# A change to a kernel

A Trainium2 kernel in raw Bass. Each change is traced through the code before it is run; then its result is given, and at the end why.

## The inputs

The reference program's inputs, by name, type and shape:

~~~text
x: float32 [12500, 256]
src: int32 [212500]
dst: int32 [212500]
edge_attr_64: float32 [212500, 64]
L0_gnn_W_message: float32 [320, 256]
L0_gnn_mlp_W0: float32 [256, 256]
L0_gnn_mlp_b0: float32 [256]
L0_gnn_mlp_W1: float32 [256, 256]
L0_gnn_mlp_b1: float32 [256]
L0_gnn_mlp_W2: float32 [256, 256]
L0_gnn_mlp_b2: float32 [256]
L0_gnn_ln_aggr_scale: float32 [256]
L0_gnn_ln_aggr_bias: float32 [256]
L0_gnn_ln_out_scale: float32 [256]
L0_gnn_ln_out_bias: float32 [256]
~~~

## The kernel

This version passes the check below. Parts that the changes do not touch are left out, as marked.

~~~python
import numpy as np
import concourse.bass as bass
from concourse import mybir
from contextlib import ExitStack
F32 = mybir.dt.float32
BF16 = mybir.dt.bfloat16
I32 = mybir.dt.int32
U8 = mybir.dt.uint8
ALU = mybir.AluOpType
ACT = mybir.ActivationFunctionType
AX = mybir.AxisListType
P = 128
D = 256
DE = 64
F = D + DE
GT = 1664
G = 8
RG = 8
OG = 4
PT = 2
BY_ROW = 32
SP_EACH = 6
ROW = 4 * D
XS = 5
IN_RING = 4
AT_ONCE = 6
EG = 3
RAW_EG = 2
AHEAD = 2
SPLIT = 3
LAG = 5
BY_SLOT = 4
COPY_ROUNDS = 4
COPIED = (1, 3, 5)
ACT_FIRST = 11
ACT_ROWS = 24
EPS_IN = 1e-5
EPS = 1e-6
def sizes(n_nodes, n_edges):
    nb = -(-n_nodes // P)
    per_load = max(k for k in range(1, 8) if nb % k == 0)
    return nb, (per_load, -(-n_edges // P)), -(-n_edges // (P * GT)) * GT
def build(nc, x, src, dst, edges, w_message, w_mlp, feature_params, row_params, out, NB, XB, T):
    NG = T // G
    RT = RG * G
    ROUNDS = NG // RG
    XB, real = XB
    ENDS = min(max(real - (NG - 1) * G, 1), G)
    NX = NB // XB
    RAWS = RG + RAW_EG
    FIRST = RG + EG
    LOOP = 3 * RG
    LOOPS = (NG - FIRST - 1) // LOOP
    MID = LOOPS * 3
    TAIL = NG - FIRST - MID * RG
    LATE = RG - TAIL
    SP_TILES = MID * RG // SP_EACH
    SP_FIRST = TAIL - 1
    def by_sp(h):
        return h % SP_EACH == SP_FIRST
    SP_AT = {h % RG: h for h in range(LOOP) if by_sp(h)}
    COPY_FROM = ROUNDS - COPY_ROUNDS
    ACT_TILES = COPY_ROUNDS * len(COPIED)
    ACT_VISITS = ACT_TILES * P // ACT_ROWS
    ACT_END = ACT_FIRST + ACT_VISITS
    def by_act(g):
        return g >= COPY_FROM * RG + AHEAD and (g - AHEAD) % RG in COPIED
    PAIRED = ROUNDS - 2 * BY_SLOT
    UNITS = []
    for n in range(NX):
        UNITS.append(("chunk", n))
        if n >= 3 and n % 2 == 1 and n < NX - 1:
            UNITS.append(("raw", sum(kind == "raw" for kind, _ in UNITS)))
    UNITS += [("raw", k) for k in range(sum(kind == "raw" for kind, _ in UNITS), RAWS)]
    EAGER = (1,)
    WIDE = max(XB, G)
    def buffer_of(n):
        return n if n < IN_RING else IN_RING + (n - IN_RING) % XS
    def use_of(n):
        return 1 if n < IN_RING else (n - IN_RING) // XS + 1
    USES = [sum(buffer_of(n) == s for n in range(NX)) for s in range(IN_RING + XS)]
    PAIRS = G // PT
    AT, VSEL, CLOSES, VISIT, W = G, G + 1, G + 2, G + 3, G + 4
    PARAMS = 16 * 5
    h_table = nc.dram_tensor("h_table", (NB * P, D), F32, kind="Internal").ap()
    dump = nc.dram_tensor("dump", (P, D), F32, kind="Internal").ap()
# ... lines 87 to 92 left out
    with ctx:
        def sb(name, shape, dt=F32):
            return ctx.enter_context(nc.sbuf_tensor(name, shape, dt))
        def bank(name, shape=(P, 512)):
            return ctx.enter_context(nc.psum_tensor(name, list(shape), F32))
        def sem(name):
            return ctx.enter_context(nc.semaphore(name))
# ... lines 100 to 102 left out
        E_, D_, C_, B_, A_ = range(LAG)
        def in_ring(first, n):
            return [ring[:, first + k, 0:D] for k in range(n)]
# ... lines 106 to 121 left out
        h_end, x_end, hb_end = xs[:, 2, 0:LAG, :], xs[:, 3, 0:LAG, :], xs[:, 4, 0:LAG, :]
        extra = xs_flat[:, 0:EG * G * F].rearrange("p (t f) -> p t f", f=F)
        EARLY = 3
        early_rows = xs_flat[0:1, EG * G * F:EG * G * F + EARLY * len(SP_AT) * P].bitcast(I32)
        late_rows = xs_flat[0:1, RAW_EG * G * F:RAW_EG * G * F + (LOOPS - EARLY) * len(SP_AT) * P].bitcast(I32)
        src_bytes = sb("src_bytes", [P, SP_TILES + ACT_TILES], I32)
        act_rows = xs_flat[:, 0:ACT_TILES * D].rearrange("p (t d) -> p t d", d=D)
        act_table = blk[0:1, 0:ACT_TILES * P].bitcast(I32)
        def staged(n):
            if n >= IN_RING:
                return xs[:, (n - IN_RING) % XS, :, :]
            first = (RG - IN_RING + n) * G * F
            return ring_flat[:, first:first + XB * D].rearrange("p (b d) -> p b d", d=D)
        def raw_tile(n, j):
            return ring[:, n * G + j, :] if n < RG else extra[:, (n - RG) * G + j, :]
# ... lines 137 to 155 left out
        whole_f = sb("whole_f", [1, 4])
        whole = sb("whole", [1, 4], I32)
        spans = sb("spans", [P, NG])
        widest = sb("widest", [P, 1])
# ... lines 160 to 187 left out
        ST = sb("ST", [P, 3, P])
# ... lines 189 to 211 left out
        st_bank, agg_bank, z_bank, y_bank, r_bank, row_bank = [
            bank(n) for n in ("st_bank", "agg_bank", "z_bank", "y_bank", "r_bank", "row_bank")]
        agg = agg_bank[:, 0:D]
        back = agg_bank[:, D:2 * D]
        zT = z_bank[:, 0:D]
        n_wrong_at = y_bank[:, D:D + 2]
        y = [z_bank[:, D:2 * D], y_bank[:, 0:D]]
        r = [r_bank[:, k * D:(k + 1) * D] for k in range(2)]
        agg_end = {B_: r_bank[:, 0:D], A_: acc_banks[:, 0, 0:D]}
        zT_end = {B_: acc_banks[:, 1, 0:D], A_: st_bank[:, 0:D]}
        y0_end = {B_: acc_banks[:, 1, D:2 * D], A_: st_bank[:, D:2 * D]}
        y1_end = {C_: y_bank[:, 0:D], B_: z_bank[:, D:2 * D], A_: acc_banks[:, 0, 0:D]}
        back_end = {E_: back, D_: agg, C_: acc_banks[:, 1, 0:D], B_: z_bank[:, 0:D], A_: st_bank[:, 0:D]}
        out_scale = row_bank[:, 0:D]
        out_bias = row_bank[:, D:2 * D]
        x_in = [sem(f"x_in{i}") for i in range(IN_RING + XS)]
        h_stored = [sem(f"h_stored{i}") for i in range(IN_RING + XS)]
        dst_in = sem("dst_in")
        last_in = sem("last_in")
        src_in = sem("src_in")
        raw_src_in = sem("raw_src_in")
        params_in = sem("params_in")
        iotas = sem("iotas")
        setup_step = sem("setup_step")
        lasts_ready = sem("lasts_ready")
        blocks_ready = sem("blocks_ready")
        dst_ready = sem("dst_ready")
        rel_ready = sem("rel_ready")
        wrong_ready = sem("wrong_ready")
        wrong_counted = sem("wrong_counted")
        x_stats_ready = sem("x_stats_ready")
        x_moments_ready = sem("x_moments_ready")
        x_std_ready = sem("x_std_ready")
        x_step = sem("x_step")
        x_norm_ready = sem("x_norm_ready")
        h_ready = sem("h_ready")
        w2_ready = sem("w2_ready")
        rows_ready = sem("rows_ready")
        tables = sem("tables")
        keys_ready = sem("keys_ready")
        raw_in = [sem(f"raw_in{k}") for k in range(RAWS)]
        raw_ready = sem("raw_ready")
        row_src_in = sem("row_src_in")
        src_shifted = sem("src_shifted")
        src_bytes_ready = sem("src_bytes_ready")
        rows_in = [sem(f"rows_in{c}") for c in range(2)]
        act_table_in = sem("act_table_in")
        early_table_in = sem("early_table_in")
        act_rows_in = sem("act_rows_in")
        gathered = [sem(f"gathered{q}") for q in range(RG * PAIRS)]
        slot_gathered = [raw_in[0:RG], x_in[0:RG]]
        slot_gathered_first = [[16 * G] * RG, [16 * n for n in USES[0:RG]]]
        edges_in = [sem(f"edges_in{k}") for k in range(RG)]
        extra_in = [sem(f"extra_in{q}") for q in range(PAIRS)]
        extra_edges_in = [sem(f"extra_edges_in{e}") for e in range(EG)]
        group_free = sem("group_free")
        onehots = sem("onehots")
        close_ready = sem("close_ready")
        h_in_in = sem("h_in_in")
        late_in = sem("late_in")
        block_closed = sem("block_closed")
        block_saved = sem("block_saved")
        st_done = sem("st_done")
        ST_ready = sem("ST_ready")
        agg_ready = sem("agg_ready")
        back_ready = sem("back_ready")
        moments_ready = sem("moments_ready")
        std_ready = sem("std_ready")
        z_ready = sem("z_ready")
        zT_done = sem("zT_done")
        u_in = sem("u_in")
        y_ready = [sem(f"y_ready{k}") for k in range(2)]
        r_ready = [sem(f"r_ready{k}") for k in range(2)]
        out_ready = sem("out_ready")
        out_stored = sem("out_stored")
        dve_step = sem("dve_step")
        rstd_ready = sem("rstd_ready")
        u2_ready = sem("u2_ready")
        STEPS = 10
        end_rows_in = sem("end_rows_in")
        end_rows_ready = sem("end_rows_ready")
        end_step = sem("end_step")
        end_v = sem("end_v")
        end_moments = sem("end_moments")
        end_std = sem("end_std")
        end_agg = sem("end_agg")
        end_z = sem("end_z")
        end_zT = sem("end_zT")
        end_uT = sem("end_uT")
        end_y0 = sem("end_y0")
        end_r0 = sem("end_r0")
        end_u1 = sem("end_u1")
        end_y1 = sem("end_y1")
        end_r1 = sem("end_r1")
        end_u2 = sem("end_u2")
        end_back = sem("end_back")
        end_out = sem("end_out")
        end_stored = sem("end_stored")
        engines = ExitStack()
        block = engines.enter_context(nc.Block())
        steer_flat = steer[:, :, :].rearrange("a g n -> a (g n)")
        def registers(eng, n):
            return [eng.alloc_register(f"number{i}_of_{n}") for i in range(n)]
        def numbers(eng, regs, table, start, *tops):
            eng.load(regs, table[0:1, bass.ds(start, len(regs))])
            return [eng.snap(r, min_val=0, max_val=tops[min(k, len(tops) - 1)]) for k, r in enumerate(regs)]
        def floored(eng, to, n):
            eng.reg_alu(to, n, 0, ALU.max)
            return eng.snap(to, min_val=0, max_val=NB - 1)
        @block.sync
        def _(sp):
            def load_x(n):
                sp.dma_start(staged(n), x_rows[:, n * XB:(n + 1) * XB, :]).then_inc(x_in[buffer_of(n)], 16)
            def load_edges(k, g, count):
                sp.wait_ge(group_free, count)
                sp.dma_start(ring[:, k * G:(k + 1) * G, D:F], edges[0, :, bass.ds(g * G, G), :]
                             ).then_inc(edges_in[k], 16)
            def load_extra_edges(e):
                sp.dma_start(extra[:, e * G:(e + 1) * G, D:F], edges[0, :, (RG + e) * G:(RG + e + 1) * G, :]
                             ).then_inc(extra_edges_in[e], 16)
            def load_src(semaphore, first, end):
                sp.dma_start(src_all[:, first:end, :].rearrange("p g j -> p (g j)"), src[0, :, first * G:end * G]
                             ).then_inc(semaphore, 16)
            def load_params():
                sp.dma_start(rows[:, :], row_params.partition_broadcast(P)).then_inc(params_in, 16)
                sp.dma_start(fp[:, :, :], feature_params).then_inc(params_in, 16)
                sp.dma_start(wl[:, :, :, :].rearrange("p l c n -> p (l c) n"),
                             w_mlp.rearrange("(k p) n -> p k n", p=P)).then_inc(params_in, 16)
                sp.dma_start(wm[:, 0:2, :], w_message[0:D, :].rearrange("(c p) n -> p c n", p=P)).then_inc(params_in, 16)
                sp.dma_start(wm[0:DE, 2, :], w_message[D:F, :]).then_inc(params_in, 16)
            load_src(raw_src_in, 0, RAWS)
            for n in range(3):
                load_x(n)
# ... lines 345 to 348 left out
            for n in range(NX):
# ... lines 350 to 356 left out
                if n == NX - 4:
                    load_src(src_in, RAWS, NG)
                if n in (NX - 3, NX - 2):
                    load_edges(n - NX + 3, n - NX + 3, n - NX + 4)
# ... lines 361 to 365 left out
            for s in range(IN_RING + XS):
                sp.wait_ge(h_stored[s], 16 * USES[s])
            for e in range(EG):
                load_extra_edges(e)
            sp.wait_ge(src_bytes_ready, 1)
            def copy_addresses(table, first, count):
                for n in range(count):
                    sp.dma_start(table[:, n * P:(n + 1) * P], src_bytes[:, first + n:first + n + 1],
                                 allow_slow_non_contiguous=True).then_inc(row_src_in, 16)
                sp.wait_ge(row_src_in, 16 * (first + count))
            copy_addresses(early_rows, 0, EARLY * len(SP_AT))
            row_regs = registers(nc.sync, BY_ROW)
            h_bytes = h_table.rearrange("r d -> (r d)").bitcast(U8)
            def load_rows(table, n, slot, landed, between):
                for c in range(P // BY_ROW):
                    nc.sync.load(row_regs, table[0:1, bass.ds(n * P + c * BY_ROW, BY_ROW)])
                    for q in range(BY_ROW):
                        at = bass.RuntimeValue.of_register_unchecked(row_regs[q], min_val=0, max_val=(NB * P - 1) * ROW)
                        lane_at = c * BY_ROW + q
                        sp.dma_start(ring[lane_at:lane_at + 1, slot, 0:D].bitcast(U8),
                                     h_bytes[bass.ds(at, ROW)].rearrange("(a n) -> a n", a=1)
                                     ).then_inc(landed, 16)
                    between(c)
            def middle_edges(o, h):
                g = o * LOOP + FIRST + h
                load_edges(h % RG, g, g + 1)
            def three_rounds(o, table, n):
                for q in range(len(SP_AT)):
                    h = q * SP_EACH + SP_FIRST
                    load_rows(table, n + q, h % RG * G + G - 1, rows_in[q % 2], lambda c: middle_edges(o, h + 1 + c))
                    for ahead in range(P // BY_ROW, SP_EACH):
                        middle_edges(o, h + 1 + ahead)
# ... lines 398 to 406 left out
            sp.dma_start(x_end, x_blocks[:, NB - LAG:NB, :]).then_inc(end_rows_in, 16)
            sp.wait_ge(tables, 1)
            passes = numbers(nc.sync, registers(nc.sync, 1), whole, 0, NB)[0]
            with nc.sync.If(passes > 1):
                with nc.sync.Fori(1, passes) as p:
# ... lines 412 to 420 left out
        def _(pool):
# ... lines 422 to 425 left out
            def gather(g, k, rows, semaphores, count=G, first=0):
                for j in range(first, count):
                    nc.gpsimd.indirect_dma_start(
                        out=ring[:, k * G + j, 0:D], out_offset=None, in_=rows,
                        in_offset=bass.IndirectOffsetOnAxis(ap=src_all[:, g, j:j + 1], axis=0),
                    ).then_inc(semaphores[j // PT], 16 * (1 + first) if j == first else 16)
            def gather_extra(e):
                staged_until = -1
                for j in range(e * G, (e + 1) * G):
                    s = ((j + 1) * F - 1) // (XB * D)
                    if s > staged_until:
                        pool.wait_ge(h_stored[IN_RING + s], 16 * USES[IN_RING + s])
                        staged_until = s
                    nc.gpsimd.indirect_dma_start(
                        out=extra[:, j, 0:D], out_offset=None, in_=x,
                        in_offset=bass.IndirectOffsetOnAxis(ap=src_all[:, RG + e, j % G:j % G + 1], axis=0),
                    ).then_inc(raw_in[RG + e], 16)
            def landed(k):
                return gathered[k * PAIRS:(k + 1) * PAIRS]
            pool.wait_ge(raw_src_in, 16)
            for k in range(RG):
                pool.wait_ge(group_free, k + 1)
                if k >= RG - IN_RING:
                    pool.wait_ge(h_stored[k - RG + IN_RING], 16)
                gather(k, k, x, [raw_in[k]] * PAIRS)
            for e in range(RAW_EG):
                gather_extra(e)
            pool.wait_ge(src_in, 16)
            for s in range(IN_RING + XS):
                pool.wait_ge(h_stored[s], 16 * USES[s])
            for g in range(RAWS, FIRST):
                for j in range(G):
                    nc.gpsimd.indirect_dma_start(
                        out=extra[:, (g - RG) * G + j, 0:D], out_offset=None, in_=h_table,
                        in_offset=bass.IndirectOffsetOnAxis(ap=src_all[:, g, j:j + 1], axis=0),
                    ).then_inc(extra_in[j // PT], 16)
            for g in range(FIRST, NG):
                k = (g - FIRST) % RG
                pool.wait_ge(group_free, g + 1 - (EG if g < FIRST + RG else 0))
                by_row = by_sp(g - FIRST) and g < NG - TAIL
                gather(g, k, h_table, landed(k), ENDS if g == NG - 1 else G - 1 if by_row else G,
                       1 if by_act(g) else 0)
            pool.wait_ge(tables, 1)
            passes = numbers(nc.gpsimd, registers(nc.gpsimd, 1), whole, 0, NB)[0]
            with nc.gpsimd.If(passes > 1):
                with nc.gpsimd.Fori(1, passes) as p:
                    for g in range(NG):
                        freed = nc.gpsimd.compute_val(p * NG + g + 1 + LATE)
                        pool.wait_ge(src_in, 16)
                        pool.wait_ge(group_free, freed)
                        k, late_round = g % RG, g // RG - PAIRED
                        gather(g, k, h_table, landed(k) if late_round < 0 else [slot_gathered[late_round // BY_SLOT][k]] * PAIRS)
                nc.gpsimd.nop()
        def acc_of(at):
            return acc_banks[:, bass.ds(at, 1), 0:F].rearrange("p a f -> p (a f)")
        def open_acc(at):
            return nc.tensor.matmul(acc_of(at), zero_w[:, :], zero_row[:, :], start=True, stop=True, skip_group_check=True)
        def layer_matmuls(layer, u, to):
            for c in range(2):
                for k in range(2):
                    mm = nc.tensor.matmul(to[:, c * P:(c + 1) * P], wl[:, layer, k, c * P:(c + 1) * P],
                                          u[:, k * P:(k + 1) * P], start=(k == 0), stop=(k == 1))
            return mm
        def transposed(z, to):
            for c in range(2):
                t = nc.tensor.transpose(to[:, c * P:(c + 1) * P], z[:, c * P:(c + 1) * P], ident[:, :])
            return t
        def aggregated(ST, to):
            for c in range(3):
                m = min(P, F - c * P)
                mm = nc.tensor.matmul(to, ST[0:m, c, :], wm[0:m, c, :], start=(c == 0), stop=(c == 2))
            return mm
        def last_layer(u, to):
            for k in range(2):
                mm = nc.tensor.matmul(to, u[:, k * P:(k + 1) * P], wl[:, 2, k, :], start=(k == 0), stop=(k == 1))
            return mm
        def sums_transposed():
            for c in range(3):
                m = min(P, F - c * P)
                t = nc.tensor.transpose(st_bank[0:m, c * P:(c + 1) * P], S_cur[:, c * P:c * P + m], ident[:, :])
            return t
# ... lines 507 to 569 left out
        def _(pe):
            pe.wait_ge(wrong_ready, 2)
            nc.tensor.matmul(n_wrong_at, ones[:, :], wrong[:, :], start=True, stop=True).then_inc(wrong_counted, 1)
            pe.wait_ge(tables, 1)
            whole_regs = registers(nc.tensor, 3)
            visit_reg, tail_reg = nc.tensor.alloc_register("visit"), nc.tensor.alloc_register("tail")
            passes, tail, tail_sel = numbers(nc.tensor, whole_regs, whole, 0, NB)
            tail = floored(nc.tensor, tail_reg, whole_regs[1])
            regs = registers(nc.tensor, W)
            for a in range(2):
                open_acc(a)
            def group(p, i, k, fetched, tiles=G):
                offset = {"raw": 0, "extra": RG, "middle": FIRST, "tail": FIRST + MID * RG, "later": 0, "later0": 0, "later1": 0}[fetched]
                g = i * (LOOP if fetched == "middle" else RG) + k + offset
                steered = numbers(nc.tensor, regs, steer_flat, g * W, *[1] * G, G - 1, 1, T)
                closes, visit = steered[CLOSES], floored(nc.tensor, visit_reg, regs[VISIT])
                hot = (k + offset) % OG * G
# ... lines 587 to 600 left out
                pe.wait_ge(onehots, p * NG + g + 1)
                raw = fetched in ("raw", "extra") and k + offset < RAWS
                if raw:
                    pe.wait_ge(raw_ready, k + offset + 1)
                def rows_of(j):
                    if raw:
                        return
                    if fetched == "extra":
                        if j % PT == 0:
                            pe.wait_ge(extra_in[j // PT], 16 * PT)
                        return
                    if fetched in ("later0", "later1"):
                        a = int(fetched[-1])
                        if j == 0:
                            pe.wait_ge(slot_gathered[a][slot], slot_gathered_first[a][slot] + ((p - 1) * BY_SLOT + i - PAIRED - a * BY_SLOT + 1) * (16 * G))
                        return
                    pair = slot * PAIRS + j // PT
                    last = j // PT == PAIRS - 1
                    if j == G - 1 and fetched == "middle" and by_sp(k):
                        n = k // SP_EACH
                        pe.wait_ge(rows_in[n % 2], (i * (len(SP_AT) // 2) + n // 2 + 1) * (16 * P))
                    if j % PT:
                        return
                    short = 0
                    if slot == TAIL - 1 and fetched != "middle":
                        short += PT - min(max(ENDS - j, 0), PT)
                    if last and slot in SP_AT and fetched == "middle":
                        first = (k // RG + 1) * PT - (1 if k >= SP_AT[slot] else 0)
                        pe.wait_ge(gathered[pair], i * (16 * (3 * PT - 1)) + first * 16)
                    else:
                        if last and slot in SP_AT:
                            short += LOOPS
                        filled = (p - 1) * PAIRED + i + 1 + MID + (1 if k < TAIL else 0) if fetched == "later" else uses
                        pe.wait_ge(gathered[pair], filled * (16 * PT) - short * 16)
                def tile(j):
                    at = steered[j]
                    return nc.tensor.matmul(acc_of(at), onehot[:, hot + j, :], rhs[:, slot * G + j, :],
                                            start=False, stop=True, skip_group_check=True)
                def close():
                    pe.wait_ge(close_ready, visit + 1)
                    at = steered[AT]
                    sel = steered[VSEL]
                    closing = rhs[:, bass.ds(at + slot * G, 1), :].rearrange("p a f -> p (a f)")
                    nc.tensor.matmul(acc_of(sel), close_hot[:, :], closing, start=False, stop=True,
                                     skip_group_check=True).then_inc(block_closed, 1)
                def up_to_last(first):
                    for j in range(first, tiles - 1):
                        rows_of(j)
                        tile(j)
                    rows_of(tiles - 1)
# ... lines 651 to 666 left out
            def close_pass():
                nc.tensor.matmul(acc_of(nc.s_assert_within(tail_sel, 0, 1)), zero_w[:, :], zero_row[:, :], start=False,
                                 stop=True, skip_group_check=True).then_inc(block_closed, 1)
            def end_pass(p):
                pe_visit(pe, nc.s_assert_within(p + tail, 0, NB - 1), nc.s_assert_within(tail_sel, 0, 1), close_pass)
            for k in range(RG):
                group(0, 0, k, "raw")
            for e in range(EG):
                group(0, 0, e, "extra")
            with nc.Fori(0, LOOPS, engines=[mybir.EngineType.PE], hint_back_edge=True) as o:
# ... lines 677 to 693 left out
        def normalised_T(zT, uT):
            for c in range(2):
                op = nc.scalar.activation(uT[:, c * P:(c + 1) * P], zT[:, c * P:(c + 1) * P], ACT.Identity,
                                          scale=fp[:, 2, c:c + 1], bias=fp[:, 3, c:c + 1])
            return op
        def relu_of(layer, y, r):
            for c in range(2):
                op = nc.scalar.activation(r[:, c * P:(c + 1) * P], y[:, c * P:(c + 1) * P], ACT.Relu,
                                          bias=fp[:, layer, c:c + 1])
            return op
        def sums_copied(ST):
            nc.scalar.activation(ST[:, 0:2, :].rearrange("p c n -> p (c n)"), st_bank[:, 0:2 * P], ACT.Copy)
            return nc.scalar.activation(ST[0:DE, 2, :], st_bank[0:DE, 2 * P:3 * P], ACT.Copy)
        def act_visit(act, n, sel, load_at, late_at, store, meanwhile=None):
            act.wait_ge(moments_ready, n + 1)
            nc.scalar.activation(std[:, :], mv[:, :, 1], ACT.Sqrt, bias=eps[:, 0:1]).then_inc(std_ready, 1)
            act.dma_start(h_in[:, :], h_blocks[:, bass.ds(load_at, 1), :].rearrange("p b d -> p (b d)")).then_inc(h_in_in, 16)
            act.dma_start(h_late[:, :], h_blocks[:, bass.ds(late_at, 1), :].rearrange("p b d -> p (b d)")).then_inc(late_in, 16)
            act.dma_start(x_late[:, :], x_blocks[:, bass.ds(late_at, 1), :].rearrange("p b d -> p (b d)")).then_inc(late_in, 16)
            if meanwhile is not None:
                meanwhile()
            act.wait_ge(zT_done, n + 1)
            normalised_T(zT, uT).then_inc(u_in, 1)
            act.wait_ge(block_closed, n + 1)
            nc.scalar.activation(S_cur[:, :], acc_of(sel), ACT.Copy).then_inc(block_saved, 1)
            act.wait_ge(out_ready, n + 1)
            act.dma_start(store, o[:, :]).then_inc(out_stored, 16)
            for layer in (1, 0):
                act.wait_ge(y_ready[layer], n + 1)
                relu_of(layer, y[layer], r[layer]).then_inc(r_ready[layer], 1)
            act.wait_ge(st_done, n + 1)
            sums_copied(ST).then_inc(ST_ready, 1)
        def act_end(act, sel, store):
            def roots(count, first, n):
                act.wait_ge(end_moments, count)
                nc.scalar.activation(std_end[:, first:first + n], mv_end[:, first:first + n, 1], ACT.Sqrt,
                                     bias=eps[:, 0:1]).then_inc(end_std, 1)
            act.wait_ge(moments_ready, NB)
            nc.scalar.activation(std[:, :], mv[:, :, 1], ACT.Sqrt, bias=eps[:, 0:1]).then_inc(std_ready, 1)
            act.wait_ge(block_closed, NB)
            nc.scalar.activation(S_cur[:, :], acc_of(sel), ACT.Copy).then_inc(block_saved, 1)
            act.wait_ge(st_done, NB)
            sums_copied(ST_end).then_inc(ST_ready, 1)
            act.wait_ge(zT_done, NB)
            normalised_T(zT, uT).then_inc(u_in, 1)
            roots(1, 0, 1)
            act.wait_ge(out_ready, NB)
            act.dma_start(store, o[:, :]).then_inc(out_stored, 16)
            act.wait_ge(end_v, 1)
            act.wait_ge(y_ready[1], NB)
            relu_of(1, y[1], r[1]).then_inc(r_ready[1], 1)
            act.wait_ge(end_zT, 1)
            normalised_T(zT_end[B_], uT_end[B_]).then_inc(end_uT, 1)
            roots(2, 1, 2)
            act.wait_ge(y_ready[0], NB)
            relu_of(0, y[0], r[0]).then_inc(r_ready[0], 1)
            act.wait_ge(end_y0, 1)
            relu_of(0, y0_end[B_], r0_end[B_]).then_inc(end_r0, 1)
            act.wait_ge(end_zT, 2)
            normalised_T(zT_end[A_], uT_end[A_]).then_inc(end_uT, 1)
            act.wait_ge(end_y0, 2)
            relu_of(0, y0_end[A_], r0_end[A_]).then_inc(end_r0, 1)
            roots(3, 3, 1)
            for k, b in enumerate((C_, B_, A_)):
                act.wait_ge(end_y1, k + 1)
                relu_of(1, y1_end[b], r1_end[b]).then_inc(end_r1, 1)
            roots(4, 4, 3)
        @block.scalar
        def _(act):
            nc.scalar.preload_act_table(ACT.Sqrt)
            def x_root(u):
                wide = XB if UNITS[u][0] == "chunk" else G
                act.wait_ge(x_moments_ready, u + 1)
                nc.scalar.activation(x_std[:, u % 2, 0:wide], x_mv[:, u % 2, 0:wide, 1], ACT.Sqrt,
                                     bias=x_eps[:, 0:1]).then_inc(x_std_ready, 1)
            def x_to_h(u):
                kind, n = UNITS[u]
                act.wait_ge(x_norm_ready, u + 1)
                for k in range(XB if kind == "chunk" else G):
                    at = staged(n)[:, k, :] if kind == "chunk" else raw_tile(n, k)[:, 0:D]
                    op = nc.scalar.activation(at, at, ACT.Relu, scale=x_rstd[:, u % 2, k:k + 1], bias=x_shift[:, u % 2, k:k + 1])
                op.then_inc(h_ready if kind == "chunk" else raw_ready, 1)
            def blocks_of_tiles():
                act.wait_ge(lasts_ready, 1)
                nc.scalar.activation(blk[:, 1:T + 1], last_i[:, :], ACT.Copy).then_inc(blocks_ready, 1)
            def destinations():
                act.wait_ge(dst_in, 16)
                nc.scalar.activation(dst_f[:, :], dst_i[:, :], ACT.Copy).then_inc(dst_ready, 1)
            def upper_keys():
                act.wait_ge(rel_ready, 1)
                nc.scalar.activation(rel[:, :], rel[:, :], ACT.Relu, bias=highest[:, 0:1],
                                     accum_out=wrong[:, 0:1]).then_inc(wrong_ready, 1)
            def lower_keys():
                act.wait_ge(rel_ready, 2)
                nc.scalar.activation(below[:, :], below[:, :], ACT.Relu, scale=-1.0,
                                     accum_out=wrong[:, 1:2]).then_inc(wrong_ready, 1)
            keys = {6: blocks_of_tiles, 7: destinations, 10: upper_keys, 12: lower_keys}
            x_root(0)
            x_to_h(0)
            for u in range(1, len(UNITS)):
                x_root(u)
                if u - 1 not in (0,) + EAGER:
                    x_to_h(u - 1)
                if u in EAGER:
                    x_to_h(u)
                if u in keys:
                    keys[u]()
                if u == len(UNITS) - 2:
                    act.wait_ge(params_in, PARAMS)
                    nc.scalar.activation(row_bank[:, :], rows[:, 0:2 * D], ACT.Copy).then_inc(rows_ready, 1)
            for s in range(IN_RING + XS):
                act.wait_ge(h_stored[s], 16 * USES[s])
            act.dma_start(h_in[:, :], h_blocks[:, 0, :]).then_inc(h_in_in, 16)
            act.dma_start(h_late[:, :], h_blocks[:, 0, :]).then_inc(late_in, 16)
            act.dma_start(x_late[:, :], x_blocks[:, 0, :]).then_inc(late_in, 16)
            act.dma_start(dump, o[:, :]).then_inc(out_stored, 16)
            x_to_h(len(UNITS) - 1)
            act.wait_ge(tables, 1)
            sel_reg = registers(nc.scalar, 1)
            def row(b):
                return out_blocks[:, bass.ds(b, 1), :].rearrange("p b d -> p (b d)")
            def copy_addresses(landed):
                act.wait_ge(src_bytes_ready, 1)
                for t in range(ACT_TILES):
                    act.dma_start(act_table[:, t * P:(t + 1) * P], src_bytes[:, SP_TILES + t:SP_TILES + t + 1],
                                  allow_slow_non_contiguous=True).then_inc(landed, 16)
            row_regs = registers(nc.scalar, ACT_ROWS)
            h_bytes = h_table.rearrange("r d -> (r d)").bitcast(U8)
            def load_rows(first):
                nc.scalar.load(row_regs, act_table[:, first:first + ACT_ROWS])
                for q in range(ACT_ROWS):
                    at = bass.RuntimeValue.of_register_unchecked(row_regs[q], min_val=0, max_val=(NB * P - 1) * ROW)
                    t, lane_at = divmod(first + q, P)
                    act.dma_start(act_rows[lane_at:lane_at + 1, t, :].bitcast(U8),
                                  h_bytes[bass.ds(at, ROW)].rearrange("(a n) -> a n", a=1)
                                  ).then_inc(act_rows_in, 16)
            early_end = numbers(nc.scalar, [nc.scalar.alloc_register("early")], whole, 3, 2)[0]
            with nc.scalar.If(early_end > 1):
                copy_addresses(early_table_in)
                act.wait_ge(early_table_in, 16 * ACT_TILES)
                act.wait_ge(group_free, RG + FIRST)
                for q in range(ACT_VISITS):
                    load_rows(q * ACT_ROWS)
            for n in range(LAG):
                sel = numbers(nc.scalar, sel_reg, visit_sel, n, 1)[0]
                act_visit(act, n, sel, max(n - 1, 0), max(n - 4, 0), dump)
            def visits(first, end):
                with nc.scalar.Fori(first, end) as n:
                    sel = numbers(nc.scalar, sel_reg, visit_sel, n, 1)[0]
                    act_visit(act, n, sel, n - 1, n - 4, row(n - LAG))
            visits(LAG, ACT_FIRST - 1)
            for n in range(ACT_FIRST - 1, ACT_END):
                def meanwhile():
                    if n == ACT_FIRST - 1:
                        copy_addresses(act_table_in)
                        return
                    if n == ACT_FIRST:
                        act.wait_ge(act_table_in, 16 * ACT_TILES)
                        act.wait_ge(group_free, RG + FIRST)
                    load_rows((n - ACT_FIRST) * ACT_ROWS)
                sel = numbers(nc.scalar, sel_reg, visit_sel, n, 1)[0]
                act_visit(act, n, sel, n - 1, n - 4, row(n - LAG), meanwhile)
            visits(ACT_END, NB - 1)
            sel = numbers(nc.scalar, sel_reg, visit_sel, NB - 1, 1)[0]
            act_end(act, sel, row(NB - 1 - LAG))
        def dve_visit(dve, n, close=None):
            def stepped(k):
                if isinstance(n, int):
                    dve.wait_ge(dve_step, n * STEPS + k)
                else:
                    steps = nc.vector.compute_val(n * STEPS + k)
                    dve.wait_ge(tables, 1)
                    dve.wait_ge(dve_step, steps)
            def step(ins):
                return ins.then_inc(dve_step, 1)
            dve.wait_ge(late_in, n * 32 + 32)
            dve.wait_ge(back_ready, n + 1)
            step(nc.vector.tensor_tensor(w0[:, :], back, h_late[:, :], ALU.add))
            dve.wait_ge(agg_ready, n + 1)
            dve.wait_ge(h_in_in, n * 16 + 16)
            step(nc.vector.scalar_tensor_tensor(v[:, :], agg, 0.0, h_in[:, :], ALU.max, ALU.add))
            stepped(1)
            step(nc.vector.tensor_tensor(w[:, :], w0[:, :], b2_row, ALU.add))
            stepped(2)
            step(nc.vector.bn_stats(stats[:, 0, :], v[:, :]))
            stepped(3)
            step(nc.vector.bn_stats(stats[:, 1, :], w[:, :]))
            step(nc.vector.tensor_tensor(xb[:, :], x_late[:, :], out_bias, ALU.add))
            stepped(4)
            nc.vector.bn_aggr(mv[:, 0, :], stats[:, 0, :])
            stepped(5)
            nc.vector.bn_aggr(mv[:, 1, :], stats[:, 1, :]).then_inc(moments_ready, 1)
            dve.wait_ge(r_ready[0], n + 1)
            dve.wait_ge(r_ready[1], n + 1)
            nc.vector.tensor_tensor(u2[:, :], u1[:, :], r[1], ALU.add).then_inc(u2_ready, 1)
            if close is not None:
                close()
            dve.wait_ge(u2_ready, n + 1)
            nc.vector.tensor_tensor(u1[:, :], uT[:, :], r[0], ALU.add)
            dve.wait_ge(moments_ready, n + 1)
            nc.vector.tensor_scalar(var[:, :], mv[:, :, 1], EPS, None, ALU.add)
            step(nc.vector.scalar_tensor_tensor(scaled[:, :], w[:, :], mv[:, 1, 0:1], out_scale, ALU.subtract, ALU.mult))
            dve.wait_ge(std_ready, n + 1)
            step(nc.vector.reciprocal(ry[:, :], std[:, :]))
            stepped(8)
            step(nc.vector.tensor_tensor(rt[:, :], ry[:, :], var[:, :], ALU.mult))
            stepped(9)
            step(nc.vector.scalar_tensor_tensor(ru[:, :], rt[:, :], -0.5, ry[:, :], ALU.mult, ALU.mult))
            stepped(10)
            nc.vector.scalar_tensor_tensor(rstd[:, :], ru[:, :], 1.5, ry[:, :], ALU.add, ALU.mult).then_inc(rstd_ready, 1)
            dve.wait_ge(rstd_ready, n + 1)
            nc.vector.tensor_scalar(z[:, :], v[:, :], mv[:, 0, 0:1], rstd[:, 0:1], ALU.subtract, ALU.mult).then_inc(z_ready, 1)
            dve.wait_ge(out_stored, n * 16 + 16)
            nc.vector.scalar_tensor_tensor(o[:, :], scaled[:, :], rstd[:, 1:2], xb[:, :], ALU.mult, ALU.add).then_inc(out_ready, 1)
        def dve_end(dve):
            steps = [0]
            def step(ins):
                steps[0] += 1
                ins.then_inc(end_step, 1)
                return steps[0]
            def need(count):
                dve.wait_ge(end_step, count)
            def moments(js):
                for j in js:
                    op = nc.vector.bn_aggr(mv_end[:, j, :], stats_end[:, j, :])
                op.then_inc(end_moments, 1)
            def roots(count, first, n, between=()):
                js = slice(first, first + n)
                dve.wait_ge(end_moments, count)
                step(nc.vector.tensor_scalar(var_end[:, js], mv_end[:, js, 1], EPS, None, ALU.add))
                dve.wait_ge(end_std, count)
                inverse_at = step(nc.vector.reciprocal(ry_end[:, js], std_end[:, js]))
                for j, b in between:
                    scale(j, b)
                need(inverse_at)
                need(step(nc.vector.tensor_tensor(rt_end[:, js], ry_end[:, js], var_end[:, js], ALU.mult)))
                need(step(nc.vector.scalar_tensor_tensor(ru_end[:, js], rt_end[:, js], -0.5, ry_end[:, js], ALU.mult, ALU.mult)))
                need(step(nc.vector.scalar_tensor_tensor(rstd_end[:, js], ru_end[:, js], 1.5, ry_end[:, js], ALU.add, ALU.mult)))
            def add_back(j, b):
                need(step(nc.vector.tensor_tensor(w_end[b], back_end[b], hb_end[:, b, :], ALU.add)))
                return step(nc.vector.bn_stats(stats_end[:, j, :], w_end[b]))
            def scale(j, b):
                return step(nc.vector.scalar_tensor_tensor(scaled_end[b], w_end[b], mv_end[:, j, 0:1], out_scale,
                                                           ALU.subtract, ALU.mult))
            def finish(j, b):
                nc.vector.scalar_tensor_tensor(o_end[b], scaled_end[b], rstd_end[:, j:j + 1], x_end[:, b, :],
                                               ALU.mult, ALU.add).then_inc(end_out, 1)
            def residual(j, b):
                dve.wait_ge(end_agg, 1 if b == B_ else 2)
                op = nc.vector.scalar_tensor_tensor(v_end[b], agg_end[b], 0.0, h_end[:, b, :], ALU.max, ALU.add)
                op.then_inc(end_v, 1)
                dve.wait_ge(end_v, 1 if b == B_ else 2)
                return step(nc.vector.bn_stats(stats_end[:, j, :], v_end[b]))
            def normalise(j, b):
                nc.vector.tensor_scalar(z_end[b], v_end[b], mv_end[:, j, 0:1], rstd_end[:, j:j + 1],
                                        ALU.subtract, ALU.mult).then_inc(end_z, 1)
            def first_layer(k, b):
                dve.wait_ge(end_r0, k)
                nc.vector.tensor_tensor(u1_end[b], uT_end[b], r0_end[b], ALU.add).then_inc(end_u1, 1)
            def second_layer(k, b):
                dve.wait_ge(end_r1, k)
                nc.vector.tensor_tensor(u2_end[b], u1_end[b], r1_end[b], ALU.add).then_inc(end_u2, 1)
# ... lines 956 to 1001 left out
        def _(dve):
            done_steps = [0]
            def step(ins):
                done_steps[0] += 1
                ins.then_inc(setup_step, 1)
                dve.wait_ge(setup_step, done_steps[0])
# ... lines 1008 to 1043 left out
            def x_aggregate(u):
                dve.wait_ge(x_stats_ready, u + 1)
                if u >= 2:
                    dve.wait_ge(x_norm_ready, u - 1)
                for k in range(XB if UNITS[u][0] == "chunk" else G):
                    op = nc.vector.bn_aggr(x_mv[:, u % 2, k, :], x_stats[:, u % 2, k, :])
                op.then_inc(x_moments_ready, 1)
            def x_moments(u):
                kind, n = UNITS[u]
                count = XB if kind == "chunk" else G
                if kind == "chunk":
                    dve.wait_ge(x_in[buffer_of(n)], 16 * use_of(n))
                else:
                    dve.wait_ge(raw_in[n], 16 * G)
                if u >= 2:
                    dve.wait_ge(x_moments_ready, u - 1)
# ... lines 1060 to 1072 left out
            def x_finish(u):
                x_aggregate(u)
                for k in range(5):
                    x_scale(u, k)
            def cast_iotas():
                dve.wait_ge(iotas, 1)
                nc.vector.tensor_copy(iota[:, :], iota_i[:, :])
                nc.vector.tensor_copy(block_start[:, :], block_start_i[:, :])
                nc.vector.tensor_scalar(parity_i[:, :], parity_i[:, :], 1, None, ALU.bitwise_and)
                step(nc.vector.tensor_copy(lane[:, :], lane_i[:, :]))
                nc.vector.tensor_copy(parity[:, :], parity_i[:, :])
                nc.vector.tensor_scalar(ident[:, :], iota[:, :], lane[:, 0:1], None, ALU.is_equal)
            def shift_lasts():
                dve.wait_ge(last_in, 16)
                nc.vector.tensor_scalar(last_i[:, :], last_i[:, :], P.bit_length() - 1, None, ALU.arith_shift_right).then_inc(lasts_ready, 1)
            def sum_blocks():
                dve.wait_ge(blocks_ready, 1)
                nc.vector.tensor_reduce(blk_sum[:, :], blk[0:1, 1:T + 1].rearrange("a (g q) -> a g q", q=G), AX.X, ALU.add)
            def check_upper():
                dve.wait_ge(dst_ready, 1)
                nc.vector.scalar_tensor_tensor(rel[:, :], blk[:, 1:T + 1], -float(P), dst_f[:, :], ALU.mult, ALU.add).then_inc(rel_ready, 1)
            def check_lower():
                nc.vector.scalar_tensor_tensor(below[:, :], blk[:, 0:T], -float(P), dst_f[:, :], ALU.mult, ALU.add).then_inc(rel_ready, 1)
                step(nc.vector.tensor_tensor(spans[:, :], blk[:, G:T + 1:G], blk[:, 0:T:G], ALU.subtract))
                nc.vector.tensor_scalar(in_time[:, :], blk[:, COPY_FROM * RG * G:COPY_FROM * RG * G + 1], float(ACT_END), None, ALU.is_ge)
                step(nc.vector.tensor_reduce(widest[:, :], spans[:, :], AX.X, ALU.max))
                nc.vector.tensor_scalar(narrow[:, :], widest[:, :], 1.0, in_time[:, 0:1], ALU.is_le, ALU.mult)
            def relative_keys():
                dve.wait_ge(wrong_counted, 1)
                step(nc.vector.tensor_reduce(n_wrong[:, :], n_wrong_at, AX.X, ALU.add))
                step(nc.vector.tensor_scalar(ok[:, :], n_wrong[:, :], 0.0, narrow[:, 0:1], ALU.is_equal, ALU.mult))
                nc.vector.tensor_copy(ok_i[:, :], ok[:, :])
                step(nc.vector.tensor_scalar(per_block[:, :], ok[:, :], -float(P), None, ALU.mult))
                step(nc.vector.scalar_tensor_tensor(dst_rel[:, 0:T], blk[:, 1:T + 1], per_block[:, 0:1], dst_f[:, :], ALU.mult, ALU.add))
                nc.vector.tensor_scalar(dst_rel[:, T:T + AHEAD * G], dst_rel[:, 0:AHEAD * G], -float(P), None, ALU.add).then_inc(keys_ready, 1)
            opened = blk[0:1, 0:T:G]
            def column(at):
                return at.rearrange("a (g q) -> a g q", q=1)
            def closing_places():
                step(nc.vector.tensor_scalar(opened_ok[:, :], opened, ok[0:1, 0:1], None, ALU.mult))
                nc.vector.tensor_copy(steer[:, :, VISIT:VISIT + 1], column(opened_ok[:, :]))
                step(nc.vector.scalar_tensor_tensor(at_f[:, :], opened, float(G), blk_sum[:, :], ALU.mult, ALU.subtract))
                step(nc.vector.tensor_scalar(at_g[:, :], at_f[:, :], float(G), float(G - 1), ALU.add, ALU.min))
            def steering():
                nc.vector.tensor_scalar(steer[:, :, 0:G], last_i[0:1, :].rearrange("a (g q) -> a g q", q=G), 1, ok_i[0:1, 0:1], ALU.bitwise_and, ALU.bitwise_and)
                nc.vector.tensor_scalar(steer[:, :, AT:AT + 1], column(at_g[:, :]), ok[0:1, 0:1], 0.0, ALU.mult, ALU.max)
                nc.vector.tensor_scalar(steer[:, :, VSEL:VSEL + 1], steer[:, :, VISIT:VISIT + 1], 1, None, ALU.bitwise_and)
                nc.vector.scalar_tensor_tensor(steer[:, :, CLOSES:CLOSES + 1], column(blk[0:1, G:T + 1:G]), ok[0:1, 0:1],
                                               column(opened_ok[:, :]), ALU.mult, ALU.subtract)
                nc.vector.tensor_scalar(visit_sel[:, :], parity[:, :], ok[0:1, 0:1], None, ALU.mult)
                nc.vector.tensor_scalar(whole_f[:, 3:4], ok[0:1, :], -1.0, 2.0, ALU.mult, ALU.add)
                nc.vector.tensor_scalar(whole_f[:, 0:1], ok[0:1, :], -float(NB - 1), float(NB), ALU.mult, ALU.add)
                nc.vector.tensor_scalar(whole_f[:, 1:2], ok[0:1, :], float(NB - 1), None, ALU.mult)
                step(nc.vector.tensor_scalar(whole_f[:, 2:3], ok[0:1, :], float((NB - 1) % 2), None, ALU.mult))
                nc.vector.tensor_copy(whole[:, :], whole_f[:, :]).then_inc(tables, 1)
            def second_layer():
                dve.wait_ge(params_in, PARAMS)
                for k in range(2):
                    op = nc.vector.tensor_tensor(wl[:, 2, k, k * P:(k + 1) * P], wl[:, 2, k, k * P:(k + 1) * P], ident[:, :], ALU.add)
                op.then_inc(w2_ready, 1)
            def byte_addresses():
                dve.wait_ge(src_in, 16)
                nc.vector.tensor_scalar(src_bytes[:, 0:SP_TILES], src_all[:, FIRST + SP_FIRST:FIRST + MID * RG:SP_EACH, G - 1],
                                        (ROW - 1).bit_length(), None, ALU.logical_shift_left)
                copied = slice(COPIED[0] + AHEAD, COPIED[-1] + AHEAD + 1, COPIED[1] - COPIED[0])
                nc.vector.tensor_scalar(
                    src_bytes[:, SP_TILES:].rearrange("p (r k) -> p r k", k=len(COPIED)),
                    src_all[:, COPY_FROM * RG:NG, 0].rearrange("p (r k) -> p r k", k=RG)[:, :, copied],
                    (ROW - 1).bit_length(), None, ALU.logical_shift_left).then_inc(src_shifted, 1)
                dve.wait_ge(src_shifted, 1)
                nc.vector.tensor_scalar(src_bytes[:, :], src_bytes[:, :], 0, (NB * P - 1) * ROW, ALU.max, ALU.min).then_inc(src_bytes_ready, 1)
            def first_onehots(a):
                dve.wait_ge(keys_ready, 1)
                for j in range(a * G, (a + 1) * G):
                    op = nc.vector.tensor_scalar(onehot[:, j, :], iota[:, :], dst_rel[:, j:j + 1], None, ALU.is_equal)
                op.then_inc(onehots, 1)
# ... lines 1149 to 1160 left out
            second_layer()
            dve.wait_ge(tables, 1)
            dve.wait_ge(rows_ready, 1)
            whole_regs = registers(nc.vector, 2)
            visit_reg, tail_reg = nc.vector.alloc_register("visit"), nc.vector.alloc_register("tail")
            passes, tail = numbers(nc.vector, whole_regs, whole, 0, NB)
            tail = floored(nc.vector, tail_reg, whole_regs[1])
            regs = registers(nc.vector, W - AT)
            def group(p, i, k, copies=False):
                g = i * RG + k
                at, _, closes, _ = numbers(nc.vector, regs, steer_flat, g * W + AT, G - 1, 1, T)
                visit = floored(nc.vector, visit_reg, regs[VISIT - AT])
                def close():
                    nc.vector.tensor_scalar(close_hot[:, :], iota[:, :],
                                            block_start[:, bass.ds(visit, 1)],
                                            dst_f[:, bass.ds(g * G + at, 1)],
                                            ALU.add, ALU.is_equal).then_inc(close_ready, 1)
# ... lines 1178 to 1191 left out
            with nc.Fori(0, COPY_FROM, engines=[mybir.EngineType.DVE], hint_back_edge=True) as i:
                for k in range(RG):
                    group(0, i, k)
            dve.wait_ge(act_rows_in, 16 * P * ACT_TILES)
            with nc.Fori(COPY_FROM, ROUNDS, engines=[mybir.EngineType.DVE], hint_back_edge=True) as i:
                for k in range(RG):
# ... lines 1198 to 1203 left out
            with nc.vector.If(passes > 1):
                with nc.vector.Fori(1, passes) as p:
                    dve_visit(dve, nc.s_assert_within(p - 1 + tail, 0, NB - 1))
                    ends = nc.vector.compute_val(p * NG + AHEAD)
                    dve.wait_ge(tables, 1)
                    dve.wait_ge(onehots, ends)
                    nc.vector.tensor_scalar(dst_rel[:, :], dst_rel[:, :], -float(P), None, ALU.add).then_inc(keys_ready, 1)
                    keys = nc.vector.compute_val(p + 1)
                    dve.wait_ge(tables, 1)
                    dve.wait_ge(keys_ready, keys)
                    with nc.Fori(0, ROUNDS, engines=[mybir.EngineType.DVE], hint_back_edge=True) as i:
# ... lines 1215 to 1221 left out
def kernel(**inputs):
    import concourse.bacc as bacc
    from concourse.bass_utils import run_bass_kernel_spmd
    L = "L0_gnn_"
    a = {k: np.asarray(v) for k, v in inputs.items()}
    n_nodes, n_edges = a["x"].shape[0], a["src"].shape[0]
    NB, XB, T = sizes(n_nodes, n_edges)
    NG = T // GT
# ... lines 1230 to 1251 left out
    args = {n: nc.dram_tensor(n, v.shape, mybir.dt.from_np(v.dtype), kind="ExternalInput").ap() for n, v in arrays.items()}
    out = nc.dram_tensor("out", (NB * P, D), F32, kind="ExternalOutput").ap()
# ... lines 1254 to 1257 left out
~~~

## The check

Each version is built for the chip and then run in the instruction-level simulator with its race detector on. The run must end, and the outputs must be finite and agree with the reference within bounds. A version can fail by a data race, a semaphore race, a deadlock, NaN or inf, wrong values, a read of memory that it has not written, or a refusal by the build. The simulator fills memory that was never written with NaN and refuses most reads of bytes that still belong to an earlier tile.

## Change 1, to the kernel above

~~~diff
--- before.py
+++ after.py
@@ -259,11 +259,11 @@
         early_table_in = sem("early_table_in")
         act_rows_in = sem("act_rows_in")
         gathered = [sem(f"gathered{q}") for q in range(RG * PAIRS)]
-        slot_gathered = [raw_in[0:RG], x_in[0:RG]]
-        slot_gathered_first = [[16 * G] * RG, [16 * n for n in USES[0:RG]]]
         edges_in = [sem(f"edges_in{k}") for k in range(RG)]
         extra_in = [sem(f"extra_in{q}") for q in range(PAIRS)]
         extra_edges_in = [sem(f"extra_edges_in{e}") for e in range(EG)]
+        slot_gathered = [raw_in[0:RG], raw_in[RG:RAWS] + extra_in + [sem(f"slot_gathered{k}") for k in range(RG - RAW_EG - PAIRS)]]
+        slot_gathered_first = [[16 * G] * RG, [16 * G] * RAW_EG + [16 * PT * (EG - RAW_EG)] * PAIRS + [0] * (RG - RAW_EG - PAIRS)]
         group_free = sem("group_free")
         onehots = sem("onehots")
         close_ready = sem("close_ready")
@@ -827,7 +827,7 @@
                     act.dma_start(act_rows[lane_at:lane_at + 1, t, :].bitcast(U8),
                                   h_bytes[bass.ds(at, ROW)].rearrange("(a n) -> a n", a=1)
                                   ).then_inc(act_rows_in, 16)
-            early_end = numbers(nc.scalar, [nc.scalar.alloc_register("early")], whole, 3, 2)[0]
+            early_end = numbers(nc.scalar, [nc.scalar.alloc_register("early")], whole, 3, 2)[0].with_bounds(min_val=1, max_val=2)
             with nc.scalar.If(early_end > 1):
                 copy_addresses(early_table_in)
                 act.wait_ge(early_table_in, 16 * ACT_TILES)
@@ -854,6 +854,9 @@
                 sel = numbers(nc.scalar, sel_reg, visit_sel, n, 1)[0]
                 act_visit(act, n, sel, n - 1, n - 4, row(n - LAG), meanwhile)
             visits(ACT_END, NB - 1)
+            rows_landed = nc.scalar.compute_val(early_end * (16 * P * ACT_TILES))
+            act.wait_ge(tables, 1)
+            act.wait_ge(act_rows_in, rows_landed)
             sel = numbers(nc.scalar, sel_reg, visit_sel, NB - 1, 1)[0]
             act_end(act, sel, row(NB - 1 - LAG))
         def dve_visit(dve, n, close=None):
~~~

### Trace

1. The hunks in order:
   - Hunk 1 moves `slot_gathered` and `slot_gathered_first` below `extra_in`. List 1 becomes `raw_in[8:10]`, `extra_in[0:4]` and new semaphores `slot_gathered0..1`, replacing `x_in[0:8]`. Its base counts change with it.
   - Hunk 2 narrows the bounds of `early_end` to 1..2.
   - Hunk 3 adds on ACT, after `visits(ACT_END, NB - 1)`, a computed count, a wait on `tables` and a wait on `act_rows_in`.

2. List lengths and names. RAWS = 8+2 = 10, PAIRS = 8/2 = 4, RG-RAW_EG-PAIRS = 2. List 1 has 2+4+2 = 8 entries, and its base list also 2+4+2 = 8. `raw_in` and `extra_in` are both bound above the new lines, and the new names collide with no printed name. The printed semaphores come to about 151, and two more make 153, against the 256 on the core, of which some are reserved.

3. Do the bases equal what those semaphores hold after pass 0? `gather_extra(e)` for e = 0, 1 issues 8 gathers of 16 on `raw_in[RG + e]`, so 128 = 16*G. `for g in range(RAWS, FIRST)` runs only g = 10, with 8 gathers on `extra_in[j // PT]`: two each, 32. The formula gives 16*2*(3-2) = 32. The new pair starts at 0. All eight match.

4. Later passes: T is a multiple of 1664, so with T = 1664, NG = 208, ROUNDS = 26 and PAIRED = 18. The pool sends rounds 22..25 to list 1 by `slot_gathered[late_round // BY_SLOT][k]`, 8 gathers of 16 per group.
   - p=1, i=22, k=0: PE waits 128 + (0+22-18-4+1)*128 = 256, and the semaphore then holds 128+128.
   - p=1, i=25, k=3 (`extra_in[1]`): 32+4*128 = 544, equal to the increments.
   - p=2, i=22, k=7: 0+(4+0+1)*128 = 640, the fifth gather of the slot.
   - In the last pass the multiplier stays 4 per pass, and for NB = 98 the value is near 50000. List 0 already reaches that size.

5. Could an old wait on a reused semaphore be met by a new increment? DVE waits `raw_in[n], 16 * G` for n = 8, 9 in pass 0, and PE waits `extra_in[j // PT], 16 * PT`. New increments come only behind `pool.wait_ge(group_free, freed)` with freed above NG. PE's group for raw 8 waits `raw_ready`, which ACT raises after DVE's normalisation. The chain therefore puts both old waits before the new increments. The part of `group` that raises `group_free` is not printed. Both users of each reused semaphore are gathers on the pool queue. `x_in` now serves only `load_x` among the printed increments, and `x_moments` still waits it by `use_of(n)`.

6. Can two rounds on one list-1 semaphore mix, as the Trainium skill's DMA page warns for two DMAs in flight on one semaphore? Round 23 of slot k is gathered only after the slot was freed, so PE had seen round 22's full count. The PE wait covers all 8 gathers at j = 0, and no partial count is relied on.

7. `early_end` reads `whole[3]`, written by DVE from `whole_f[:, 3:4]` = -ok+2. `ok` is 0 or 1 from comparisons multiplied together, so the value is 1 or 2. The new bounds are true. `act.wait_ge(tables, 1)` precedes the load, and the register "early" is loaded once. It lives longer, next to 24 row registers, while SP holds 32 in its own `row_regs`. How the builder treats `with_bounds` is not shown.

8. The added wait: ACT_TILES = 4*3 = 12 and ACT_VISITS = 12*128/24 = 64. One full set of `load_rows` gives 64*24*16 = 24576 = 16*P*ACT_TILES.
   - Valid keys: ok = 1, early_end = 1, only visits 11..74 issue rows, total 24576, wait 24576.
   - Otherwise: early_end = 2, the `If` body adds 24576, total 49152, wait 49152.
   
   Every increment is issued on ACT before the wait and needs only its own DMA, so the wait cannot hang. It demands the exact final total, so no partial count satisfies it. 49152 exceeds the 32768 that `rows_in` reaches, yet the semaphore already climbed there on that path.

9. Is the value ready for the wait? `compute_val`, then `wait_ge(tables, 1)`, then the computed wait repeats the pattern in `stepped`. `tables` is at 1 throughout. Could stalling ACT before `act_end` close a cycle? DVE's `act_rows_in` wait asks for 24576, already issued, and no row DMA depends on `act_end`.

10. Weighing: the riskiest new access is the reuse of `extra_in` and `raw_in[8:10]`. It is closed by `pool.wait_ge(group_free, freed)` and the bases 128 and 32. Builder acceptance of `with_bounds` and the size of the computed wait remain small doubts. The forecast is a pass.

Verdict before the run: it passes the check (chance of passing: 85 in 100).

### Result

The version was refused by the build.

~~~text
loaded_wait: it waits on a semaphore against a value that is loaded from memory and that nothing bounds; a chip waits for ever on a negative one: load it with value_load(min_val=, max_val=), which asserts them, or wait against max(value, 0): ['Activation_tmp_28310']
~~~

## Trying a fix

The build refuses a semaphore wait whose count comes from memory without a bound that is enforced. The only such wait that the change adds is `act.wait_ge(act_rows_in, rows_landed)` on ACT, which agrees with the name `Activation_tmp_28310`. Its count is `early_end * (16 * P * ACT_TILES)`, and `early_end` is loaded from `whole[3]`. Neither `numbers` nor `with_bounds(min_val=1, max_val=2)` emits a clamp; both only declare a range. Step 9 compares the wait with `stepped`, but the `tail` used there passes through `floored`, which takes a maximum with 0. The repair supplies that maximum at run time. Flooring beside the wait leaves the `If` and the count's arithmetic alone. The other printed waits on loaded values use `visit` or `tail`, both floored; `passes` only steers branches and loops.

~~~diff
--- before.py
+++ after.py
@@ -828,5 +828,6 @@
                                   h_bytes[bass.ds(at, ROW)].rearrange("(a n) -> a n", a=1)
                                   ).then_inc(act_rows_in, 16)
-            early_end = numbers(nc.scalar, [nc.scalar.alloc_register("early")], whole, 3, 2)[0].with_bounds(min_val=1, max_val=2)
+            early_reg, landed_reg = nc.scalar.alloc_register("early"), nc.scalar.alloc_register("landed")
+            early_end = numbers(nc.scalar, [early_reg], whole, 3, 2)[0].with_bounds(min_val=1, max_val=2)
             with nc.scalar.If(early_end > 1):
                 copy_addresses(early_table_in)
@@ -855,5 +856,6 @@
                 act_visit(act, n, sel, n - 1, n - 4, row(n - LAG), meanwhile)
             visits(ACT_END, NB - 1)
-            rows_landed = nc.scalar.compute_val(early_end * (16 * P * ACT_TILES))
+            row_sets = floored(nc.scalar, landed_reg, early_reg).with_bounds(min_val=1, max_val=2)
+            rows_landed = nc.scalar.compute_val(row_sets * (16 * P * ACT_TILES))
             act.wait_ge(tables, 1)
             act.wait_ge(act_rows_in, rows_landed)
~~~

The count now passes through a maximum with 0 before the multiplication, the form that `tail` already has on the Vector engine, so the refusal should go. The value stays 1 or 2, and the wait still asks for 24576 or 49152. One more register is allocated, and `early_reg` is never rewritten. The remaining risk is a fault in the reused gather semaphores that the refusal hid; the counts there agree, so a pass is likelier. Chance of passing: 82 in 100.

The patched version passed the check.

The run confirms that a maximum with 0 executed before the multiplication satisfies the build, and that the simulator finds no further fault; the patched version was not run on a chip. The patch cures the fault for the check: an executed clamp replaces a declared bound. The printed tables still give 1 or 2, and for these values the maximum changes nothing, so the wait asks for the same counts as in the refused version. It adds no order and gives up nothing of the change. The run does not test the first two hunks alone.

## Why change 1 failed

The message's rule decides: a wait's target that is loaded from memory needs a lower bound that the program itself enforces, by an asserting load or a maximum with 0. The printed code writes only 1 or 2 into `whole[3]` (`-ok + 2`, with `ok` 0 or 1), but the check does not follow the values written there. Before the change, `early_end` fed only an `If`, so no wait depended on it.

On a chip. The build refuses this version, so no program exists and nothing reaches a chip.

The trace in hindsight. Step 7's "The new bounds are true" holds for the values, but the step left `with_bounds` as behaviour not shown and did not ask whether an executed instruction bounds the loaded word. Step 9's comparison with `stepped` holds for the order of the computation and the waits, but the step did not follow the value back to its load, where `stepped` has a floored `tail` and the new wait has none. Step 10 kept builder acceptance as a small doubt and forecast a pass.

The printed code hints at the difference. `numbers` already snaps with `min_val=0`, and still PE and DVE pass the values that enter waits, `visit` and `tail`, through `floored`. That shows only the habit of the kernel; the rule itself stands in the message.

The counts in steps 3 and 8 recompute correctly, and so do the waits worked out in step 4 for T = 1664. Step 8's remark on `rows_in` reaching 32768 and step 4's 50000 rest on sizes that the printed inputs and `sizes` fix. The semaphore regrouping was not the reported fault, and the patched version passed with it in place.

To carry over. When a change makes a semaphore wait's target depend on a value loaded from memory, check that an executed clamp or asserting load bounds it, as `floored` does here; a declared range on the snapped value does not count.
